# A change to a kernel

A Trainium2 kernel in raw Bass. Each change is traced through the code before it is run; then its result is given, and at the end why.

## The inputs

The reference program's inputs, by name, type and shape:

~~~text
L0_attn_a_u: float32 [1, 2048, 128]
L0_attn_a_W_in: float32 [770, 128]
L0_attn_a_conv_w: float32 [512, 4]
L0_attn_a_conv_b: float32 [512]
L0_attn_a_dt_bias: float32 [2]
L0_attn_a_A_log: float32 [2]
L0_attn_a_D: float32 [2]
L0_attn_a_norm_w: float32 [256]
L0_attn_a_W_out: float32 [128, 256]
L0_attn_b_w_qkv_w: float32 [384, 128]
L0_attn_b_w_qkv_b: float32 [384]
L0_attn_b_w_out_w: float32 [128, 128]
L0_attn_b_w_out_b: float32 [128]
L0_ffn_gate_w: float32 [128, 8]
L0_ffn_gate_b: float32 [8]
L0_ffn_w1: float32 [8, 128, 512]
L0_ffn_b1: float32 [8, 512]
L0_ffn_w2: float32 [8, 512, 128]
L0_ffn_b2: float32 [8, 128]
~~~

## The kernel

This version passes the check below. Parts that the changes do not touch are left out, as marked.

~~~python
from contextlib import ExitStack
import numpy as np
import concourse.bass as bass
from concourse import mybir
ALU = mybir.AluOpType
ACT = mybir.ActivationFunctionType
AX = mybir.AxisListType
F32 = mybir.dt.float32
BF16 = mybir.dt.bfloat16
P = 128
D = 128
BANK = 512
EPS = 1e-5
BIG = 1e30
HEADS, DH = 16, 8
# ... lines 16 to 22 left out
def constants(nc, ctx, S):
    sb = lambda name, shape: ctx.enter_context(nc.sbuf_tensor(name, shape, F32))
    S.ident = sb("ident", [P, P])
    S.upper = sb("upper", [P, P])
    S.cap = sb("cap", [P, P])
    S.ones = sb("ones", [P, P])
    S.headmask = sb("headmask", [P, HEADS])
    filled = ctx.enter_context(nc.semaphore("const_filled"))
    built = ctx.enter_context(nc.semaphore("const_built"))
    with nc.Block() as block:
        @block.gpsimd
        def _(pool):
            nc.gpsimd.memset(S.ident[:], 0.0)
# ... lines 36 to 39 left out
            nc.gpsimd.affine_select(out=S.ident[:], in_=S.ident[:], compare_op=ALU.not_equal, fill=1.0,
# ... lines 41 to 48 left out
            nc.gpsimd.affine_select(out=S.headmask[:], in_=S.headmask[:], compare_op=ALU.is_ge, fill=0.0, base=0,
                                    pattern=[[-DH, HEADS]], channel_multiplier=1).then_inc(built, 1)
            pool.wait_ge(built, 3)
            nc.gpsimd.affine_select(out=S.headmask[:], in_=S.headmask[:], compare_op=ALU.is_ge, fill=0.0, base=DH - 1,
                                    pattern=[[DH, HEADS]], channel_multiplier=-1).then_inc(built, 1)
            pool.wait_ge(built, 4)
class Norm:
    def __init__(self, nc, ctx, tag, S):
        sem = lambda n: ctx.enter_context(nc.semaphore(f"{tag}_{n}"))
        self.S = S
        self.stats_done, self.chain, self.var_ready = sem("stats_done"), sem("stat_chain"), sem("var_ready")
        self.sqrt_done, self.normed = sem("sqrt_done"), sem("normed")
        self.turned, self.stored = sem("turned"), sem("hT_stored")
    def all(self):
        return [self.stats_done, self.chain, self.var_ready, self.sqrt_done, self.normed, self.turned, self.stored]
    def vector(self, v, NT):
        S = self.S
# ... lines 66 to 77 left out
        step(v.tensor_scalar(a(5), a(2), 1.0 / D, EPS, ALU.mult, ALU.add))
        v.scalar_tensor_tensor(a(6), a(4), 0.25, a(5), ALU.mult, ALU.add).then_inc(self.var_ready, 1)
        v.wait_ge(self.sqrt_done, 1)
        step(v.reciprocal(a(0), a(7)))
# ... lines 82 to 84 left out
        for b in (1, 3):
            v.wait_ge(self.turned, 4 * (b + 1))
            v.tensor_copy(S.hT[:, b * BANK:(b + 1) * BANK], S.ps[:, b * BANK:(b + 1) * BANK]).then_inc(self.stored, 1)
    def scalar(self, act, NT):
        S = self.S
        act.wait_ge(self.var_ready, 1)
        act.activation(S.sm[:, 7, 0:NT], S.sm[:, 6, 0:NT], ACT.Sqrt).then_inc(self.sqrt_done, 1)
        for b in (0, 2):
            act.wait_ge(self.turned, 4 * (b + 1))
            act.copy(S.hT[:, b * BANK:(b + 1) * BANK], S.ps[:, b * BANK:(b + 1) * BANK]).then_inc(self.stored, 1)
    def tensor(self, pe, NT):
        S = self.S
        for t in range(NT):
            pe.wait_ge(self.normed, t + 1)
            pe.transpose(S.ps[:, bass.ds(t * P, P)], S.hn[:, t, :], S.ident[:]).then_inc(self.turned, 1)
        pe.wait_ge(self.stored, NT * P // BANK)
def mamba(nc, ctx, S, A):
    with ExitStack() as own:
        sb = lambda name, shape: own.enter_context(nc.sbuf_tensor(name, shape, F32))
        sem = lambda name: ctx.enter_context(nc.semaphore("m_" + name))
        NT, T, H, G = S.NT, S.T, 2, 4
        w_in = sb("w_in", [P, A["w_in"].shape[1]])
        w_mo = sb("w_mo", [P, H, D])
# ... lines 108 to 130 left out
        names = ("xin_ready xin_stored z_ready z_stored dt_ready dt_stored dt_chain pad_zero conv_step act_chain silu_done "
                 "cs_ready cs_stored dec_done wdt_done uda_done csb_ready ec_done arg_done exp_done turned xt_stored g_ready "
                 "mix_done y_ready y_done ds_ready state_done yn_chain ssq_done rms_sqrt yn_done ygt_ready ygt_stored "
                 "o_ready res_done diag_done sumsq const_done").split()
        s = {n: sem(n) for n in names}
        ps = S.ps
        block = own.enter_context(nc.Block())
        @block.sync
        def _(sp):
# ... lines 140 to 148 left out
        def _(pe):
# ... lines 150 to 173 left out
            def chunk(c, u):
                tk = bass.ds(c * P, P)
                for k in range(3):
                    ins = pe.transpose(ps[:, u * BANK + k * P:u * BANK + (k + 1) * P], xc[:, k, tk], S.ident[:])
                ins.then_inc(s["turned"], 1)
# ... lines 179 to 202 left out
            for i in range(NT // 2):
                for u in range(2):
                    t = i * 2 + u
                    pe.wait_ge(s["yn_done"], t + 1)
                    for h in range(H):
                        ins = pe.transpose(ps[:, u * BANK + h * P:u * BANK + (h + 1) * P],
                                           y[:, t, h * P:(h + 1) * P], S.ident[:])
                    ins.then_inc(s["ygt_ready"], 1)
                    pe.wait_ge(s["ygt_stored"], t + 1)
                    for h in range(H):
                        ins = pe.matmul(ps[:, (2 + u) * BANK:(2 + u) * BANK + D], ygT[:, u, h, :], w_mo[:, h, :],
# ... lines 214 to 217 left out
        def _(act):
            norm.scalar(act, NT)
            for n in range(G * 4):
                g, c = n // 4, n % 4
                act.wait_ge(s["xin_ready"], n + 1)
                act.copy(xp[:, g, 3 + c * BANK:3 + (c + 1) * BANK],
# ... lines 224 to 240 left out
            def chunk(c, u):
                act.wait_ge(s["turned"], c + 1)
                act.copy(xt[:, u, :], ps[:, u * BANK:u * BANK + 3 * P]).then_inc(s["xt_stored"], 1)
# ... lines 244 to 262 left out
        def _(pool):
# ... lines 264 to 266 left out
            for h in range(H):
                ins = nc.gpsimd.tensor_scalar(diagD[:, h, :], S.ident[:], rows[:, 2, h:h + 1], None, ALU.mult)
            ins.then_inc(s["const_done"], 1)
        @block.vector
        def _(v):
# ... lines 272 to 351 left out
            link(v.reciprocal(S.sm[:, 3, 0:NT], S.sm[:, 1, 0:NT]))
# ... lines 353 to 355 left out
            with v.Fori(0, NT // 2) as i:
                for u in range(2):
                    t = i * 2 + u
                    v.wait_ge(s["o_ready"], t + 1)
                    v.tensor_tensor(S.x[:, t, :], S.x[:, t, :], ps[:, (2 + u) * BANK:(2 + u) * BANK + D],
                                    ALU.add).then_inc(s["res_done"], 1)
            v.wait_ge(s["res_done"], NT)
def moe_semaphores(nc, ctx):
    sem = lambda n: ctx.enter_context(nc.semaphore("moe_" + n))
    names = ("loaded gate_ready gate_chain top_done top_diff exp_done comb_done combt_ready combt_stored "
             "bias_ready acc_init iota_done h_ready hid_ready y_ready y_added stored w_loaded "
             "w1_loaded_0 w1_loaded_1 w2_loaded_0 w2_loaded_1 gate").split()
    return {n: sem(n) for n in names}
def moe(nc, S, A, tag, s, norm, out=None):
    with ExitStack() as own:
        sb = lambda name, shape, dt=F32: own.enter_context(nc.sbuf_tensor(f"{tag}_{name}", shape, dt))
        NT, T, E, FB = S.NT, S.T, 8, 4
        NC = T // BANK
        w1 = sb("w1", [P, 2, FB * P])
        w2 = sb("w2", [P, 2, FB, D])
        b1 = sb("b1", [P, E * FB])
        b2 = sb("b2", [E, D])
# ... lines 378 to 389 left out
        ps = S.ps
# ... lines 391 to 393 left out
        def _(sp):
# ... lines 395 to 413 left out
        def _(pool):
            nc.gpsimd.iota(iot[:], pattern=[[0, NT], [1, E]], base=0, channel_multiplier=0,
                           allow_small_or_imprecise_dtypes=True).then_inc(s["iota_done"], 1)
        @block.tensor
        def _(pe):
# ... lines 419 to 439 left out
            for t in range(NT):
                pe.transpose(ps[0:E, bass.ds(t * P, P)], comb[:, t, :], S.ident[:]).then_inc(s["combt_ready"], 1)
# ... lines 442 to 448 left out
            def expert(i, u, last=False):
                e = i * 2 + u
                pe.wait_ge(s[f"w2_loaded_{u}"], i * 16 + 16)
                for c in range(NC):
# ... lines 453 to 455 left out
                    elif not last:
# ... lines 457 to 464 left out
            expert(E // 2 - 1, 1, last=True)
        @block.scalar
        def _(act):
# ... lines 468 to 470 left out
            for c in range(NC):
                act.wait_ge(s["combt_ready"], 4 * (c + 1))
                act.copy(combT[:, c * BANK:(c + 1) * BANK], ps[0:E, c * BANK:(c + 1) * BANK]).then_inc(
                    s["combt_stored"], 1)
            act.wait_ge(s["w_loaded"], 16)
            def gelus(e, c, first=False):
# ... lines 477 to 480 left out
                act.sem_inc(s["gate"], 1)
# ... lines 482 to 491 left out
        def _(v):
# ... lines 493 to 513 left out
            step(v.reciprocal(S.sm[:, 3, 0:NT], S.sm[:, 2, 0:NT]))
# ... lines 515 to 518 left out
            for c in range(NC):
                v.wait_ge(s["bias_ready"], 4 * (c + 1))
                v.tensor_tensor(acc[:, 4 * c:4 * c + 4, :], acc[:, 4 * c:4 * c + 4, :],
                                ps[:, c * BANK:(c + 1) * BANK].rearrange("p (t d) -> p t d", d=D),
                                ALU.add).then_inc(s["acc_init"], 1)
            v.wait_ge(s["acc_init"], NC)
            v.sem_inc(s["y_added"], 1)
# ... lines 526 to 543 left out
def attention(nc, ctx, S, A):
    with ExitStack() as own:
        NT, T = S.NT, S.T
        NCH = T // BANK
        sb = lambda name, shape, dt=F32: own.enter_context(nc.sbuf_tensor("at_" + name, shape, dt))
        sem = lambda name: ctx.enter_context(nc.semaphore("at_" + name))
        qT = sb("qT", [P, T])
        kT = sb("kT", [P, T])
        V = sb("V", [P, NT, HEADS, DH + 1])
        wo = sb("wo", [P, D])
        count = sb("count", [P, NT * HEADS])
        parts = nc.dram_tensor("qk_parts", (2, HEADS, PARTS, DH, T), BF16, kind="Internal").ap()
        project_qkv(nc, ctx, S, A, qT, kT, V, wo, parts)
        select_and_mix(nc, ctx, S, parts, V, count)
        redo(nc, ctx, S, qT, kT, V, count)
        project_out(nc, ctx, S, A, wo)
def project_qkv(nc, ctx, S, A, qT, kT, V, wo, parts):
    with ExitStack() as own:
        NT, T = S.NT, S.T
        NCH = T // BANK
        sb = lambda name, shape, dt=F32: own.enter_context(nc.sbuf_tensor("qk_" + name, shape, dt))
        wqk = sb("wqk", [P, 2, P])
        bqk = sb("bqk", [P, 2])
        wv = sb("wv", [P, D])
        bv = sb("bv", [P, D])
        bo = sb("bo", [P, D])
# ... lines 570 to 572 left out
        s = {n: ctx.enter_context(nc.semaphore("qk_" + n)) for n in
             "loaded ready_a ready_v stored_a stored_v v_ready v_stored res high_done left_done_0 left_done_1 mid_done low_done_0 low_done_1 kept_in_dram".split()}
        ps = S.ps
        block = own.enter_context(nc.Block())
        @block.sync
        def _(sp):
            sp.dma_start(wqk[:], A["wqk"]).then_inc(s["loaded"], 16)
            sp.dma_start(bqk[:], A["bqk"]).then_inc(s["loaded"], 16)
            sp.dma_start(wv[:], A["wv"]).then_inc(s["loaded"], 16)
            sp.dma_start(bv[:], A["bv"].partition_broadcast(P)).then_inc(s["loaded"], 16)
            sp.dma_start(wo[:], A["w_o"]).then_inc(s["loaded"], 16)
            sp.dma_start(bo[:], A["b_o"].partition_broadcast(P)).then_inc(s["loaded"], 16)
            for k, done in enumerate(("high_done", "mid_done", "low_done")):
                for side in range(2):
                    if k < 2:
                        sp.wait_ge(s[done], side + 1)
                    else:
                        sp.wait_ge(s[f"{done}_{side}"], 1)
                    sp.dma_start(parts[side, :, k, :, :], part[:, side, k, :]).then_inc(s["kept_in_dram"], 16)
            sp.wait_ge(s["kept_in_dram"], 16 * 2 * PARTS)
        items = [(side, c) for side in range(2) for c in range(NCH)]
        @block.tensor
        def _(pe):
            norm.tensor(pe, NT)
            pe.wait_ge(s["loaded"], 96)
            for n, (side, c) in enumerate(items):
                who = "a" if c % 2 == 0 else "v"
                if n >= NCH:
                    pe.wait_ge(s["stored_" + who], n // NCH * 2 - 1 + c // 2)
                pe.matmul(ps[:, c * BANK:(c + 1) * BANK], wqk[:, side, :], S.hT[:, c * BANK:(c + 1) * BANK],
                          start=True, stop=True).then_inc(s["ready_" + who], 1)
            for t in range(NT):
                pe.matmul(ps[:, 4 * BANK + t * D:4 * BANK + (t + 1) * D], S.hT[:, t * P:(t + 1) * P], wv[:],
                          start=True, stop=True).then_inc(s["v_ready"], 1)
        @block.scalar
        def _(act):
            norm.scalar(act, NT)
            act.wait_ge(s["loaded"], 96)
            for n, (side, c) in enumerate(items):
                if c % 2 == 0:
                    act.wait_ge(s["ready_a"], n // NCH * 2 + c // 2 + 1)
                    act.activation((qT, kT)[side][:, c * BANK:(c + 1) * BANK], ps[:, c * BANK:(c + 1) * BANK],
                                   ACT.Identity,
                                   bias=bqk[:, side:side + 1]).then_inc(s["stored_a"], 1)
            for side in range(2):
                act.wait_ge(s["stored_a"], NCH // 2 * (side + 1))
                act.wait_ge(s["stored_v"], NCH // 2 * (side + 1))
                act.copy(part[:, side, 0, :], (qT, kT)[side][:]).then_inc(s["high_done"], 1)
            for side in range(2):
                act.wait_ge(s[f"left_done_{side}"], 1)
                act.copy(part[:, side, 1, :], left[:, side, :]).then_inc(s["mid_done"], 1)
        @block.gpsimd
        def _(pool):
            nc.gpsimd.memset(V[:, :, :, DH:DH + 1], 1.0)
            pool.wait_ge(s["high_done"], 2)
            nc.gpsimd.tensor_tensor(left[:, 1, :], kT[:], part[:, 1, 0, :], ALU.subtract).then_inc(s["left_done_1"], 1)
            pool.wait_ge(s["mid_done"], 2)
            nc.gpsimd.tensor_tensor(part[:, 1, 2, :], left[:, 1, :], part[:, 1, 1, :],
                                    ALU.subtract).then_inc(s["low_done_1"], 1)
        @block.vector
        def _(v):
            norm.vector(v, NT)
            v.wait_ge(s["loaded"], 96)
            v.tensor_tensor(S.x[:], S.x[:], S.hn[:], ALU.add).then_inc(s["res"], 1)
            v.wait_ge(s["res"], 1)
            v.tensor_tensor(S.x[:], S.x[:], bo[:].unsqueeze(1).to_broadcast([P, NT, D]), ALU.add).then_inc(s["res"], 1)
            for n, (side, c) in enumerate(items):
                if c % 2 == 1:
                    v.wait_ge(s["ready_v"], n // NCH * 2 + c // 2 + 1)
                    v.tensor_scalar((qT, kT)[side][:, c * BANK:(c + 1) * BANK], ps[:, c * BANK:(c + 1) * BANK],
                                    bqk[:, side:side + 1], None,
                                    ALU.add).then_inc(s["stored_v"], 1)
            v.wait_ge(s["high_done"], 1)
            v.tensor_tensor(left[:, 0, :], qT[:], part[:, 0, 0, :], ALU.subtract).then_inc(s["left_done_0"], 1)
            for c in range(NCH):
                v.wait_ge(s["v_ready"], 4 * (c + 1))
                v.tensor_tensor(V[:, 4 * c:4 * c + 4, :, 0:DH],
                                ps[:, (4 + c) * BANK:(5 + c) * BANK].rearrange("p (t h d) -> p t h d", h=HEADS, d=DH),
                                bv[:].rearrange("p (h d) -> p h d", d=DH).unsqueeze(1).to_broadcast(
                                    [P, 4, HEADS, DH]), ALU.add).then_inc(s["v_stored"], 1)
            v.wait_ge(s["mid_done"], 1)
            v.tensor_tensor(part[:, 0, 2, :], left[:, 0, :], part[:, 0, 1, :], ALU.subtract).then_inc(
                s["low_done_0"], 1)
def ge(eng, sem, value):
    if not (isinstance(value, int) and value <= 0):
        eng.wait_ge(sem, value)
def select_and_mix(nc, ctx, S, parts, V, count):
    with ExitStack() as own:
# ... lines 661 to 666 stand in the diff
        SEG = T // SEGS
        sb = lambda name, shape, dt=F32: own.enter_context(nc.sbuf_tensor("sm_" + name, shape, dt))
        qh = sb("qh", [ROWS, 2, T], BF16)
        kh = sb("kh", [ROWS, 2, T], BF16)
        sc = sb("sc", [P, 4, T])
        ex = sb("ex", [P, 4, T])
        side = sb("side", [P, 2, T], mybir.dt.bfloat16)
        drop = sb("drop", [P, 2, T], BF16)
        low = sb("low", [P, 2, T])
        pr = sb("pr", [P, 2, T])
        pT = sb("pT", [P, 2, T])
        cand = sb("cand", [P, 2, SEGS * 8])
        tops = sb("tops", [P, 2, ROUNDS, 8])
        nmax = sb("nmax", [P, 4, 1])
        rank = sb("rank", [P, 2, 1])
# ... lines 682 to 693 stand in the diff
        def tile(it, j):
            return it * BODY + j, (it % 2) * BODY + j, it // 2
        def at(start, size):
            return slice(start, start + size) if isinstance(start, int) else bass.ds(start, size)
        def run(eng, step, first=0, last=0):
            for j in range(BODY):
                step(0, j)
            with eng.Fori(1, N // BODY - 1) as it:
                for j in range(BODY):
                    step(it, j)
            for j in range(BODY):
                step(N // BODY - 1, j)
        def before(it, j, k):
            if j >= k:
                return it, j - k
            if isinstance(it, int) and it == 0:
                return None
            return it - 1, j - k + BODY
        def after(it, j, k):
            if j + k < BODY:
                return it, j + k
            if isinstance(it, int) and it == N // BODY - 1:
                return None
            return it + 1, j + k - BODY
        @block.sync
        def _(sp):
            def load(h, slot):
                for a in range(PARTS):
                    r = slice(a * PARTS * DH, (a + 1) * PARTS * DH)
                    qa = parts[0, at(h, 1), a, :, :].to_broadcast([PARTS, DH, T])
                    kb = parts[1, at(h, 1), :, :, :].rearrange("o b d t -> (o b d) t")
                    sp.dma_start(qh[r, at(slot, 1), :], qa).then_inc(s["head_loaded"], 16)
                    sp.dma_start(kh[r, at(slot, 1), :], kb).then_inc(s["head_loaded"], 16)
            load(0, 0)
            sp.wait_ge(s["head_loaded"], 16 * 2 * PARTS)
            sp.sem_inc(s["head_ready"], 1)
            load(1, 1)
            sp.wait_ge(s["head_loaded"], 2 * 16 * 2 * PARTS)
            sp.sem_inc(s["head_ready"], 1)
            with sp.Fori(1, HEADS // 2) as i:
                for u in range(2):
                    h = i * 2 + u
                    sp.wait_ge(s["s_ready"], (i * 2 - 1 + u) * NT)
                    load(h, u)
                    sp.wait_ge(s["head_loaded"], (h + 1) * 16 * 2 * PARTS)
                    sp.sem_inc(s["head_ready"], 1)
        @block.gpsimd
        def _(pool):
            nc.gpsimd.iota(iota8[:], pattern=[[1, 8]], base=0, channel_multiplier=0,
                           allow_small_or_imprecise_dtypes=True).then_inc(s["iota"], 1)
            def below(it, j):
                n = tile(it, j)[0]
                pool.wait_ge(s["side_done"], n + 1)
                pool.wait_ge(s["exp_done"], n + 1)
                ge(pool, s["next_done"], n - 1)
                nc.gpsimd.tensor_tensor(low[:, j % 2, :], ex[:, j % 4, :], side[:, j % 2, :],
                                        ALU.mult).then_inc(s["low_done"], 1)
            def keep(it, j):
                n = tile(it, j)[0]
                pool.wait_ge(s["dropped"], n + 1)
# ... lines 754 to 760 stand in the diff
                    keep(*old)
            run(pool, step)
            keep(N // BODY - 1, BODY - 1)
        @block.tensor
        def _(pe):
            qf = qh[:].rearrange("r u t -> r (u t)")
            kf = kh[:].rearrange("r u t -> r (u t)")
            vf = V[:].rearrange("p t h d -> p t (h d)")
            def scores(it, j):
                n, qt, h = tile(it, j)
                if j == 0:
                    pe.wait_ge(s["head_ready"], h + 1)
                ge(pe, s["sc_stored"], n)
                for c in range(NCH):
                    ins = pe.matmul(ps[:, c * BANK:(c + 1) * BANK], qf[:, at((h % 2) * T + qt * P, P)],
                                    kf[:, at((h % 2) * T + c * BANK, BANK)], start=True, stop=True)
                ins.then_inc(s["s_ready"], 1)
            def turn(it, j, groups):
                n = tile(it, j)[0]
                pe.wait_ge(s["kept"], n + 1)
                for b in groups:
                    if b == 0:
                        ge(pe, s["pt_stored"], n * (NCH - 1))
                    elif b == 1:
                        ge(pe, s["pt_stored_v"], n)
                    else:
                        pe.wait_ge(s["pt_stored"], n * (NCH - 1) + b - 1)
                    for k in range(4):
                        kb = b * 4 + k
                        ins = pe.transpose(ps[:, (4 + b % 2) * BANK + k * P:(4 + b % 2) * BANK + (k + 1) * P],
# ... lines 791 to 825 stand in the diff
                n = tile(it, j)[0]
                act.wait_ge(s["s_ready"], n + 1)
                ge(act, s["side_done"], n - 3)
                act.copy(sc[:, j % 4, :], ps[:, 0:T]).then_inc(s["sc_stored"], 1)
            def exps(it, j):
                n = tile(it, j)[0]
                act.wait_ge(s["max_ready"], n + 1)
                ge(act, s["kept"], n - 3)
                act.activation(ex[:, j % 4, :], sc[:, j % 4, :], ACT.Exp, scale=SCALE,
                               bias=nmax[:, j % 4, :]).then_inc(s["exp_done"], 1)
            def signs(it, j):
                n = tile(it, j)[0]
                act.wait_ge(s["pivot_ready"], n + 1)
                ge(act, s["low_done"], n - 1)
                act.activation(side[:, j % 2, :], sc[:, j % 4, :], ACT.Sign, scale=-1.0,
                               bias=tops[:, j % 2, ROUNDS - 1, 7:8],
                               accum_out=above[:, j % 4, :]).then_inc(s["side_done"], 1)
            def signs_kept(it, j):
                n = tile(it, j)[0]
                act.wait_ge(s["kth_done"], n + 1)
                ge(act, s["kept"], n - 1)
                ge(act, s["dropped"], n)
                act.sem_inc(s["gate"], 1)
                act.activation(drop[:, j % 2, :], ex[:, j % 4, :], ACT.Sign, scale=-(1.0 + 2.0 ** -23),
                               bias=kth[:, j % 2, :], accum_out=count[:, at(n, 1)]).then_inc(s["dropped"], 1)
            def move_turned(it, j, groups):
                n = tile(it, j)[0]
                ge(act, s["mixed"], n - 1)
                for b in groups:
                    act.wait_ge(s["turned"], n * NCH + b + 1)
# ... lines 856 to 866 stand in the diff
                    copy_scores(*nxt)
                if old:
                    move_turned(*old, range(1, NCH - 1))
                signs(it, j)
                old = before(it, j, 1)
                if old:
                    signs_kept(*old)
            run(act, step)
# ... lines 875 to 881 stand in the diff
                return v.max(cand[:, j % 2, k * 8:(k + 1) * 8], sc[:, j % 4, k:T:SEGS])
            def select(it, j):
                n = tile(it, j)[0]
                nxt = after(it, j, 1)
                if nxt:
                    v.wait_ge(s["sc_stored"], n + 2)
                    v.sem_inc(s["gate"], 1)
                c, todo = cand[:, j % 2, :], list(range(SEGS)) if nxt else []
                base = 2 * ROUNDS * j
                for r in range(ROUNDS):
                    top = tops[:, j % 2, r, :]
                    v.max(top, c).then_inc(s["chain"], 1)
                    if todo:
                        ins = seg_max(nxt[1], todo.pop(0))
                    v.wait_ge(s["chain"], base + 2 * r + 1)
                    if r == 0:
                        v.tensor_scalar(nmax[:, j % 4, :], tops[:, j % 2, 0, 0:1], -SCALE, None,
                                        ALU.mult).then_inc(s["max_ready"], 1)
                    if r < ROUNDS - 1:
                        v.match_replace(c, top, c, LOWEST).then_inc(s["chain"], 1)
                    else:
                        v.sem_inc(s["chain"], 1)
                        v.sem_inc(s["pivot_ready"], 1)
                    if todo:
                        ins = seg_max(nxt[1], todo.pop(0))
                    if r < ROUNDS - 1:
                        v.wait_ge(s["chain"], base + 2 * r + 2)
                while todo:
                    ins = seg_max(nxt[1], todo.pop(0))
                if nxt:
                    ins.then_inc(s["seg_done"], 1)
            def find(it, j, old):
                n = tile(it, j)[0]
                if old:
                    invert(*old)
                v.wait_ge(s["side_done"], n + 1)
                v.tensor_scalar(rank[:, j % 2, :], above[:, j % 4, :], 0.5, TOPK - 1 - (T + 1) / 2.0, ALU.mult,
                                ALU.add).then_inc(s["rank_done"], 1)
                v.wait_ge(s["low_done"], n + 1)
                v.sem_inc(s["gate"], 1)
                v.max(nextT[:, j % 2, :], low[:, j % 2, :]).then_inc(s["next_done"], 1)
                if old:
                    output(*old)
                v.wait_ge(s["next_done"], n + 1)
                v.scalar_tensor_tensor(pick[:, j % 2, :], iota8[:], rank[:, j % 2, :], nextT[:, j % 2, :],
# ... lines 927 to 940 stand in the diff
                v.wait_ge(s["turned"], n * NCH + NCH)
                ge(v, s["mixed"], n - 1)
                v.tensor_scalar(pT[:, j % 2, (NCH - 1) * BANK:], ps[:, 5 * BANK:6 * BANK], -1.0, 0.0, ALU.mult,
                                ALU.max).then_inc(s["pt_stored_v"], 1)
            v.wait_ge(s["iota"], 1)
            v.wait_ge(s["sc_stored"], 1)
            for k in range(SEGS):
                ins = seg_max(0, k)
            ins.then_inc(s["seg_done"], 1)
            def step(it, j):
                if j == 0 :
                    v.sem_clear(s["chain"])
                n = tile(it, j)[0]
                v.wait_ge(s["seg_done"], n + 1)
                v.sem_inc(s["gate"], 1)
# ... lines 956 to 968 stand in the diff
                output(last, j)
def redo(nc, ctx, S, qT, kT, V, count):
    with ExitStack() as own:
        NT, T = S.NT, S.T
        NCH, NB = T // BANK, T // P
        N = NT * HEADS
        HALVES = N // P
        SCALE = 1.0 / float(np.sqrt(DH))
        I32 = mybir.dt.int32
        sb = lambda name, shape, dt=F32: own.enter_context(nc.sbuf_tensor("re_" + name, shape, dt))
        bad = sb("bad", [P, N])
        flag = sb("flag", [P, HALVES])
        row = sb("row", [1, 2, N])
        per = sb("per", [1, HEADS])
        flag_i = sb("flag_i", [1, N], I32)
        order_i = sb("order_i", [1, N], I32)
        per_i = sb("per_i", [1, HEADS], I32)
        qs = sb("qs", [P, P])
        sc = sb("sc", [P, T])
        rest = sb("rest", [P, T])
        ex = sb("ex", [P, T])
        pr = sb("pr", [P, T])
        pT = sb("pT", [P, T])
        tops = sb("tops", [P, TOPK // 8, 8])
        nmax = sb("nmax", [P, 1])
        den = sb("den", [P, 1])
        rden = sb("rden", [P, 1])
        names = ("bad_done flag_sum flag_done rows_ready rows_done ints_done redone qs_ready s_ready sc_stored chain "
                 "max_ready exp_done kept turned pt_stored mixed rden_done gate").split()
        s = {n: ctx.enter_context(nc.semaphore("re_" + n)) for n in names}
        ps = S.ps
        block = own.enter_context(nc.Block())
        def each_flagged(eng, body):
            eng.wait_ge(s["ints_done"], 4)
            with eng.Fori(0, HEADS) as h:
                with eng.If(eng.value_load(per_i[0:1, bass.ds(h, 1)], min_val=0, max_val=NT) > 0):
                    with eng.Fori(0, NT) as qt:
                        n = h * NT + qt
                        with eng.If(eng.value_load(flag_i[0:1, bass.ds(n, 1)], min_val=0, max_val=1) > 0):
                            k = eng.value_load(order_i[0:1, bass.ds(n, 1)], min_val=0, max_val=N - 1)
                            eng.wait_ge(s["redone"], k + 1)
                            eng.sem_inc(s["gate"], 1)
                            body(qt, h, k)
        @block.gpsimd
        def _(pool):
            def body(qt, h, k):
                nc.gpsimd.tensor_tensor(qs[:], qT[:, bass.ds(qt * P, P)],
                                        S.headmask[:, bass.ds(h, 1)].to_broadcast([P, P]),
                                        ALU.mult).then_inc(s["qs_ready"], 1)
            each_flagged(pool, body)
        @block.tensor
        def _(pe):
            vf = V[:].rearrange("p t h d -> p t (h d)")
            pe.wait_ge(s["bad_done"], 1)
            for i in range(HALVES):
                ins = pe.matmul(ps[:, i:i + 1], bad[:, i * P:(i + 1) * P], S.ones[:, 0:1], start=True, stop=True)
            ins.then_inc(s["flag_sum"], 1)
            pe.wait_ge(s["flag_done"], 1)
            for i in range(HALVES):
                pe.matmul(ps[0:1, BANK + i * P:BANK + (i + 1) * P], flag[:, i:i + 1], S.ident[:], start=True, stop=True)
                for k in range(i + 1):
                    ins = pe.matmul(ps[0:1, 2 * BANK + i * P:2 * BANK + (i + 1) * P], flag[:, k:k + 1],
                                    S.upper[:] if k == i else S.ones[:], start=(k == 0), stop=(k == i))
            ins.then_inc(s["rows_ready"], 1)
            def body(qt, h, k):
                pe.wait_ge(s["qs_ready"], k + 1)
                for c in range(NCH):
                    ins = pe.matmul(ps[:, c * BANK:(c + 1) * BANK], qs[:], kT[:, c * BANK:(c + 1) * BANK],
                                    start=True, stop=True)
                ins.then_inc(s["s_ready"], 1)
                pe.wait_ge(s["kept"], k + 1)
                for b in range(NB):
                    ins = pe.transpose(ps[:, b * P:(b + 1) * P], pr[:, b * P:(b + 1) * P], S.ident[:])
                ins.then_inc(s["turned"], 1)
                pe.wait_ge(s["pt_stored"], k + 1)
                for b in range(NB):
                    ins = pe.matmul(ps[:, 6 * BANK:6 * BANK + DH], pT[:, b * P:(b + 1) * P],
                                    vf[:, b, bass.ds(h * (DH + 1), DH)], start=(b == 0), stop=(b == NB - 1))
                ins.then_inc(s["mixed"], 1)
            each_flagged(pe, body)
        @block.scalar
        def _(act):
            def body(qt, h, k):
                act.wait_ge(s["s_ready"], k + 1)
                act.copy(sc[:], ps[:, 0:T]).then_inc(s["sc_stored"], 1)
                act.wait_ge(s["max_ready"], k + 1)
                act.activation(ex[:], sc[:], ACT.Exp, scale=SCALE, bias=nmax[:]).then_inc(s["exp_done"], 1)
                act.wait_ge(s["turned"], k + 1)
                act.copy(pT[:], ps[:, 0:T]).then_inc(s["pt_stored"], 1)
            each_flagged(act, body)
        @block.vector
        def _(v):
# ... lines 1061 to 1072 left out
            v.sem_inc(s["redone"], 1)
            v.tensor_copy(per_i[:], per[:]).then_inc(s["ints_done"], 1)
            def body(qt, h, k):
                v.sem_clear(s["chain"])
                v.wait_ge(s["sc_stored"], k + 1)
                v.sem_inc(s["gate"], 1)
# ... lines 1079 to 1085 left out
                v.scalar_tensor_tensor(pr[:], rest[:], LOWEST, ex[:], ALU.is_le, ALU.mult,
                                       accum_out=den[:]).then_inc(s["kept"], 1)
                v.wait_ge(s["kept"], k + 1)
                v.reciprocal(rden[:], den[:]).then_inc(s["rden_done"], 1)
                v.wait_ge(s["rden_done"], k + 1)
                v.wait_ge(s["mixed"], k + 1)
                v.sem_inc(s["gate"], 1)
                v.tensor_scalar(S.hT[:, bass.ds(qt * D + h * DH, DH)], ps[:, 6 * BANK:6 * BANK + DH], rden[:], None,
                                ALU.mult).then_inc(s["redone"], 1)
            each_flagged(v, body)
def project_out(nc, ctx, S, A, wo):
    with ExitStack() as own:
        NT, T = S.NT, S.T
        s = {n: ctx.enter_context(nc.semaphore("po_" + n)) for n in "turned stored ready added".split()}
        aT = own.enter_context(nc.sbuf_tensor("po_aT", [P, T], F32))
        ps = S.ps
        block = own.enter_context(nc.Block())
        @block.tensor
        def _(pe):
            for t in range(NT):
                pe.transpose(ps[:, t * P:(t + 1) * P], S.hT[:, t * P:(t + 1) * P], S.ident[:]).then_inc(s["turned"], 1)
            for t in range(NT):
                if t % 4 == 0:
                    pe.wait_ge(s["stored"], t // 4 + 1)
                pe.matmul(ps[:, 4 * BANK + t * D:4 * BANK + (t + 1) * D], aT[:, t * P:(t + 1) * P], wo[:], start=True,
                          stop=True).then_inc(s["ready"], 1)
        @block.scalar
        def _(act):
            for b in range(4):
                act.wait_ge(s["turned"], 4 * (b + 1))
                act.copy(aT[:, b * BANK:(b + 1) * BANK], ps[:, b * BANK:(b + 1) * BANK]).then_inc(s["stored"], 1)
        @block.vector
        def _(v):
            for b in range(4):
                v.wait_ge(s["ready"], 4 * (b + 1))
                v.tensor_tensor(S.x[:, 4 * b:4 * b + 4, :], S.x[:, 4 * b:4 * b + 4, :],
                                ps[:, (4 + b) * BANK:(5 + b) * BANK].rearrange("p (t d) -> p t d", d=D),
# ... lines 1123 to 1126 left out
def program(nc, ins, out, stages):
    S, A = Shared(), ins
    S.T = A["u"].shape[0]
    S.NT = S.T // P
    with ExitStack() as ctx:
        sb = lambda name, shape: ctx.enter_context(nc.sbuf_tensor(name, shape, F32))
        S.x = sb("x", [P, S.NT, D])
        S.hn = sb("hn", [P, S.NT, D])
        S.hT = sb("hT", [P, S.T])
        S.st = sb("st", [P, S.NT, 6])
        S.sm = sb("sm", [P, 8, S.NT])
        S.ps = ctx.enter_context(nc.psum_tensor("ps", [P, 8 * BANK], F32))
        S.x_loaded = ctx.enter_context(nc.semaphore("x_loaded"))
        S.m_loaded = ctx.enter_context(nc.semaphore("m_loaded"))
# ... lines 1141 to 1152 left out
def clear(nc, sems):
    with nc.Block() as block:
        @block.gpsimd
        def _(pool):
            for sem in sems:
                pool.sem_clear(sem)
def write_out(nc, ctx, S, out):
    stored = ctx.enter_context(nc.semaphore("stored"))
    with nc.Block() as block:
        @block.sync
        def _(sp):
            sp.dma_start(out.rearrange("(t p) d -> p t d", p=P), S.x[:]).then_inc(stored, 16)
            sp.wait_ge(stored, 16)
def kernel(**inputs):
# ... lines 1167 to 1172 left out
    qkv = i["L0_attn_b_w_qkv_w"].reshape(HEADS, 3, DH, D).transpose(3, 1, 0, 2).reshape(D, 3, HEADS * DH)
    bias = i["L0_attn_b_w_qkv_b"].reshape(HEADS, 3, DH).transpose(0, 2, 1).reshape(HEADS * DH, 3)
    arrays = {
        "u": u.reshape(-1, D),
# ... lines 1177 to 1201 left out
    out = nc.dram_tensor("out_x", (u.shape[1], D), _mybir.dt.float32, kind="ExternalOutput").ap()
# ... lines 1203 to 1206 left out
~~~

## The check

Each version is built for the chip and then run in the instruction-level simulator with its race detector on. The run must end, and the outputs must be finite and agree with the reference within bounds. A version can fail by a data race, a semaphore race, a deadlock, NaN or inf, wrong values, a read of memory that it has not written, or a refusal by the build. The simulator fills memory that was never written with NaN and refuses most reads of bytes that still belong to an earlier tile. The race detector takes semaphore waits and drains, with what follows from them, as order. Queue order serves between TensorE's matmuls and transposes, except in the row-tile case below; on another engine it does not order a compute instruction's write after an earlier compute instruction's read, whatever the distance. It also counts as data races, when nothing orders them, two engines on one PSUM bank and 32-partition quadrant, reads included; two matmuls from different row tiles of one tiling mode into one bank and quadrant; and two Pool instructions in which different Q7 cores both read or both write the same 16 partitions, the cores being counted from each operand's start partition. A wait on an engine's compute instruction covers its earlier compute instructions. Most reads of SBUF or PSUM bytes last written under another tensor's name are refused, padding included.

## Change 1, to the kernel above

~~~diff
--- before.py
+++ after.py
@@ -661,6 +661,7 @@
         NT, T = S.NT, S.T
         NCH, NB = T // BANK, T // P
         SCALE = 1.0 / float(np.sqrt(DH))
+        HALF = NT // 4
         BODY = NT // 2
         ROWS = PARTS * PARTS * DH
         N = NT * HEADS
@@ -682,12 +683,14 @@
         nextT = sb("nextT", [P, 2, 8])
         pick = sb("pick", [P, 2, 8])
         kth = sb("kth", [P, 2, 1])
+        vh = sb("vh", [P, 2, NB, DH + 1])
+        outT = sb("outT", [DH + 1, P])
         rden = sb("rden", [P, 2, 1])
         above = sb("above", [P, 4, 1])
         iota8 = sb("iota8", [P, 8])
         attn = S.hT
         names = ("head_loaded head_ready s_ready sc_stored seg_done max_ready exp_done pivot_ready side_done low_done chain "
-                 "rank_done next_done kth_done dropped kept turned pt_stored pt_stored_v mixed rden_done attn_done gate iota").split()
+                 "rank_done next_done kth_done dropped kept turned pt_stored pt_stored_v v_ready mixed out_stored out_turned rden_done attn_done gate iota").split()
         s = {n: ctx.enter_context(nc.semaphore("sm_" + n)) for n in names}
         ps = S.ps
         block = own.enter_context(nc.Block())
@@ -754,7 +757,15 @@
                 ge(pool, s["turned"], (n - 1) * NCH)
                 nc.gpsimd.tensor_tensor(pr[:, j % 2, :], ex[:, j % 4, :], drop[:, j % 2, :],
                                         ALU.mult).then_inc(s["kept"], 1)
+            def copy_v(it, half):
+                n, _, h = tile(it, half * HALF)
+                ge(pool, s["mixed"], n - HALF if isinstance(n, int) and n < BODY else n - BODY + HALF)
+                pool.sem_inc(s["gate"], 1)
+                nc.gpsimd.tensor_copy(vh[:, half, :, :], V[:].rearrange("p t h d -> p t (h d)")[:, :, at(h * (DH + 1), DH + 1)]).then_inc(
+                    s["v_ready"], 1)
             def step(it, j):
+                if j % HALF == 1:
+                    copy_v(it, j // HALF)
                 below(it, j)
                 old = before(it, j, 1)
                 if old:
@@ -791,35 +802,48 @@
                                            pr[:, j % 2, kb * P:(kb + 1) * P], S.ident[:])
                     ins.then_inc(s["turned"], 1)
             def mix(it, j):
-                n, qt, h = tile(it, j)
+                n = tile(it, j)[0]
+                if j % HALF == 0:
+                    pe.wait_ge(s["v_ready"], it * (BODY // HALF) + j // HALF + 1)
                 pe.wait_ge(s["pt_stored"], n * (NCH - 1) + NCH - 1)
                 pe.wait_ge(s["pt_stored_v"], n + 1)
-                ge(pe, s["attn_done"], n - 1)
+                ge(pe, s["out_stored"], n)
                 for kb in range(NB):
-                    ins = pe.matmul(ps[:, (6 + j % 2) * BANK:(6 + j % 2) * BANK + DH + 1],
-                                    pT[:, j % 2, kb * P:(kb + 1) * P], vf[:, kb, at(h * (DH + 1), DH + 1)],
-                                    start=(kb == 0), stop=(kb == NB - 1))
+                    ins = pe.matmul(ps[0:DH + 1, 6 * BANK:6 * BANK + P], vh[:, j // HALF, kb, :],
+                                    pT[:, j % 2, kb * P:(kb + 1) * P], start=(kb == 0), stop=(kb == NB - 1))
                 ins.then_inc(s["mixed"], 1)
+            def turn_back(it, j):
+                n = tile(it, j)[0]
+                pe.wait_ge(s["out_stored"], n + 1)
+                ge(pe, s["attn_done"], n)
+                pe.sem_inc(s["gate"], 1)
+                pe.transpose(ps[:, 7 * BANK:7 * BANK + DH + 1], outT[:], S.ident[0:DH + 1, 0:DH + 1]).then_inc(
+                    s["out_turned"], 1)
             EARLY, LATE = range(NCH // 2), range(NCH // 2, NCH)
             scores(0, 0)
             scores(0, 1)
             def step(it, j):
-                nxt, new, old = after(it, j, 2), before(it, j, 3), before(it, j, 4)
+                nxt, new, old, out = after(it, j, 2), before(it, j, 3), before(it, j, 4), before(it, j, 6)
                 if old:
                     turn(*old, LATE)
                 if nxt:
                     scores(*nxt)
+                if out:
+                    turn_back(*out)
                 if new:
                     turn(*new, EARLY)
                 if old:
                     mix(*old)
             run(pe, step)
             last = N // BODY - 1
+            turn_back(last, BODY - 6)
             for j in range(BODY - 4, BODY):
                 turn(last, j, LATE)
                 if j + 1 < BODY:
                     turn(last, j + 1, EARLY)
+                turn_back(last, j - 1)
                 mix(last, j)
+            turn_back(last, BODY - 1)
         @block.scalar
         def _(act):
             def copy_scores(it, j):
@@ -856,11 +880,19 @@
                     act.activation(pT[:, j % 2, b * BANK:(b + 1) * BANK],
                                    ps[:, (4 + b % 2) * BANK:(5 + b % 2) * BANK], ACT.Relu,
                                    scale=-1.0).then_inc(s["pt_stored"], 1)
+            def store_out(it, j):
+                n = tile(it, j)[0]
+                act.wait_ge(s["mixed"], n + 1)
+                ge(act, s["out_turned"], n)
+                act.copy(outT[:], ps[0:DH + 1, 6 * BANK:6 * BANK + P]).then_inc(s["out_stored"], 1)
             copy_scores(0, 0)
             copy_scores(0, 1)
             def step(it, j):
                 nxt, old = after(it, j, 2), before(it, j, 3)
                 exps(it, j)
+                out = before(it, j, 5)
+                if out:
+                    store_out(*out)
                 if old:
                     move_turned(*old, range(1))
                 if nxt:
@@ -875,7 +907,10 @@
             last = N // BODY - 1
             signs_kept(last, BODY - 1)
             for j in (BODY - 3, BODY - 2, BODY - 1):
+                store_out(last, j - 2)
                 move_turned(last, j, range(NCH - 1))
+            store_out(last, BODY - 2)
+            store_out(last, BODY - 1)
         @block.vector
         def _(v):
             def seg_max(j, k):
@@ -927,14 +962,14 @@
                                        ALU.is_equal, ALU.mult, accum_out=kth[:, j % 2, :]).then_inc(s["kth_done"], 1)
             def invert(it, j):
                 n = tile(it, j)[0]
-                v.wait_ge(s["mixed"], n + 1)
-                v.reciprocal(rden[:, j % 2, :], ps[:, (6 + j % 2) * BANK + DH:(6 + j % 2) * BANK + DH + 1]).then_inc(
+                v.wait_ge(s["out_turned"], n + 1)
+                v.reciprocal(rden[:, j % 2, :], ps[:, 7 * BANK + DH:7 * BANK + DH + 1]).then_inc(
                     s["rden_done"], 1)
             def output(it, j):
                 n, qt, h = tile(it, j)
                 v.wait_ge(s["rden_done"], n + 1)
                 v.sem_inc(s["gate"], 1)
-                v.tensor_scalar(attn[:, at(qt * D + h * DH, DH)], ps[:, (6 + j % 2) * BANK:(6 + j % 2) * BANK + DH],
+                v.tensor_scalar(attn[:, at(qt * D + h * DH, DH)], ps[:, 7 * BANK:7 * BANK + DH],
                                 rden[:, j % 2, :], None, ALU.mult).then_inc(s["attn_done"], 1)
             def move_last(it, j):
                 n = tile(it, j)[0]
@@ -956,13 +991,16 @@
                 select(it, j)
                 old = before(it, j, 1)
                 if old:
-                    find(*old, before(it, j, 4))
+                    find(*old, before(it, j, 6))
                 old = before(it, j, 3)
                 if old:
                     move_last(*old)
             run(v, step)
             last = N // BODY - 1
-            find(last, BODY - 1, (last, BODY - 4))
+            find(last, BODY - 1, (last, BODY - 6))
+            for j in (BODY - 5, BODY - 4):
+                invert(last, j)
+                output(last, j)
             for j in (BODY - 3, BODY - 2, BODY - 1):
                 move_last(last, j)
                 invert(last, j)
~~~

### Trace

1. The diff, in order:
   - `HALF = NT // 4`.
   - New SBUF tensors `vh` [128,2,16,9] and `outT` [9,128]; new semaphores `v_ready`, `out_stored`, `out_turned`.
   - Pool: `copy_v` at j%HALF==1 fills a `vh` slot and waits on `mixed`.
   - PE: `mix` writes ps[0:9] in bank 6 from `vh` and waits on `v_ready` and `out_stored`. `turn_back` transposes `outT` into bank 7. Both loop and tail gain `turn_back` calls.
   - ACT: `store_out` copies bank 6 to `outT`, with new tail calls.
   - DVE: `invert` and `output` read bank 7, the lag goes from 3 tiles to 5 behind `find`, and the tail gains a loop over j=3,4.

2. Sizes. Four PSUM banks hold T, so T=2048, NT=16, NCH=4, BODY=8, HALF=4, N=256, 32 trips. `vh` adds 1152 bytes and `outT` 512 bytes per partition. Visible tensors: shared and constants 27584, attention 27136, the large ones here 147456, together 202176. Small tensors and the new ones bring this to about 205000, against about 212992 usable by the Trainium skill's SBUF page. Growth is small and the margin is above 5 KiB.

3. Operands. `mix` has stationary [128,9], moving [128,128] and output [9,128] in one bank. `turn_back` has input [9,128], identity [9,9] and output [128,9]. ACT reads PSUM and writes fp32 SBUF, while Pool touches only SBUF. Row 8 of `outT` is the denominator from the ones column of `V`, so after the turn it lies at column DH, where `reciprocal` reads. These are legal and consistent.

4. Can `copy_v` overwrite a slot still being read? For trip it, half k, n=8it+4k. The slot's former users are n-8..n-5, so `mixed` must reach n-4. Both branches give n-4: trip 0 gives -4 and 0 (skipped), trip 1 gives 4 and 8, trip 31 gives 244 and 248. `mix` at j=0 and j=4 waits for 2it+1 and 2it+2. `V` was finished in an earlier block. This closes.

5. Bank 6 and `outT`. `mix(n)` waits `out_stored` ≥ n, so ACT has read tile n-1. `store_out(n)` waits `mixed` ≥ n+1 and `out_turned` ≥ n, so the transpose of n-1 has read `outT`. Bank 7: `turn_back(n)` waits `out_stored` ≥ n+1 and `attn_done` ≥ n, so DVE's reads of tile n-1 are over. `invert(n)` waits `out_turned` ≥ n+1. The rewrite of `rden` slot j%2 follows `output(n-2)` through that same `attn_done` wait. No unordered access appears.

6. Did the removed DVE wait on `mixed` guard anything else? `pT` has its own wait `mixed` ≥ n-1 in `move_last` and `move_turned`. `tops`, `nmax`, `kth` and `nextT` are covered by `side_done` waits in `find`. That removal uncovers nothing.

7. Steady-state order at global step m.
   - PE: LATE(m-4), scores(m+2), turn_back(m-6), EARLY(m-3), mix(m-4).
   - ACT: exps(m), store_out(m-5), move b0 of m-3, copy_scores(m+2), the rest of the moves, signs(m), signs_kept(m-1).
   - DVE: select(m), invert(m-6), output(m-6), move_last(m-3).
   
   turn_back(m-6) needs store_out(m-6), from ACT step m-1, and output(m-7), from DVE step m-1. EARLY(m-3) needs move_last(m-4) from DVE step m-1, which needs LATE(m-4), issued earlier in this PE step. DVE's invert(m-6) needs turn_back(m-6), which sits before EARLY. mix(m-4) needs store_out(m-5), which needs turn_back(m-6), also earlier. The loop advances. At m=6, tile 0 is turned after its store at m=5.

8. Tail counts. After step 255, PE has mixed through 251 and turned back through 249. ACT has stored through 250. DVE has output through 249 and run move_last through 252, so `pt_stored_v`=253. Tail calls cover 250..255 on PE, 251..255 on ACT and 250..255 on DVE. Coverage is complete; order remains.

9. Tail order. PE issues turn_back(250). Then j=4: LATE(252), EARLY(253), turn_back(251), mix(252). EARLY(253) has b=1 waiting `pt_stored_v` ≥ 253, which is met. turn_back(251) needs store_out(251), the first store of ACT's tail, and output(250) from `find(last, BODY - 1, (last, BODY - 6))`. Both arrive. `out_turned` is now 252.

10. PE at j=5: LATE(253), then `turn(last, j + 1, EARLY)`, which is tile 254. Its b=1 branch is `ge(pe, s["pt_stored_v"], n)` with n=254. The 254th increment comes only from move_last(253). Where does DVE issue it? After `find`, DVE runs `for j in (BODY - 5, BODY - 4): invert; output`, tiles 251 and 252, and only then `move_last(last, j)` with j=5, tile 253.

11. invert(251) passes with `out_turned`=252. invert(252) waits `v.wait_ge(s["out_turned"], n + 1)`, which is 253. That increment is turn_back(252), PE's `turn_back(last, j - 1)` at j=5, issued after EARLY(254). So PE waits for `pt_stored_v`=254 before turn_back(252), while DVE waits for `out_turned`=253 before move_last(253). Could ACT free either? It increments neither semaphore. Queues issue in order, so the cycle has no exit. The steady loop escapes it because turn_back there precedes EARLY; the tail puts it after.

12. No race or bad operand was found before this point. The cycle depends on no timing: it is met on every schedule at the end of the last trip, with 254 against 253 on one side and 253 against 252 on the other. The forecast is a hang in the tail of `select_and_mix`.

Verdict before the run: it deadlocks (chance of passing: 3 in 100).

### Result

The version deadlocked.

~~~text
DeadlockException: Deadlock detected!
simulate(): machine quiescent with 16 timeline(s) still parked — deadlock:
  Core 0: DVE waits for PE, PE waits for DVE.
  The program has branches, so an instruction said to be still to come may never run.
  Core 0: DVE is stuck at I-6588 (Reciprocal, kernel.py:966): sm_out_turned (Sem224) is 252 and must be >= 253. PE I-4079 (Matmult, kernel.py:820) would add 1, but comes 5 instructions after I-4072, where PE is stuck; 3 more instructions would add to it.
  Core 0: PE is stuck at I-4072 (Matmult, kernel.py:801): sm_pt_stored_v (Sem220) is 253 and must be >= 254. DVE I-6594 (TensorScalarPtr, kernel.py:978)
~~~

## Trying a fix

Steps 10 and 11 found this cycle: PE is stuck at `sm_pt_stored_v` 253 of 254, in EARLY(254), and DVE's Reciprocal, invert(252), at `sm_out_turned` 252 of 253. The repair must issue `turn_back(last, j - 1)` before the next EARLY, the loop's own order.

~~~diff
--- before.py
+++ after.py
@@ -840,7 +840,7 @@
             for j in range(BODY - 4, BODY):
                 turn(last, j, LATE)
+                turn_back(last, j - 1)
                 if j + 1 < BODY:
                     turn(last, j + 1, EARLY)
-                turn_back(last, j - 1)
                 mix(last, j)
             turn_back(last, BODY - 1)
~~~

At j=5 turn_back(252) needs store_out(252), which follows move_turned(253) and thus LATE(253), issued earlier, and output(251), already reachable. DVE then passes invert(252) and issues move_last(253), freeing EARLY(254). The same order closes for 253 to 255, and all counts stay equal. No wait is removed, so bank 6, bank 7 and `outT` keep their guards. The remaining risk is a fault that the hang hid, in the tail or in later blocks. Chance of passing: 91 in 100.

The patched version passed the check.

The pass confirms that the tail now drains and that no second fault stood behind the hang in the simulator; the patched version was not run on a chip. The patch cures the cycle with no wait added or removed. It gives up only the tail's EARLY turns ahead of `turn_back`. "The repair must issue" is too strong: DVE issuing `move_last` of 253 before `invert` of 252 would also break this cycle. By itself that would not be enough: `invert` of 253 would then wait for `turn_back` of 253, behind the EARLY turn of 255 that waits for `move_last` of 254. That `move_last` would have to come before `invert` of 253 as well.

## Why change 1 failed

The rule comes from the code and the message: a wait blocks everything behind it in its in-order instruction stream. Before the change, DVE's tail waited for `mixed`, and the `mix` call it needed for a tile stood ahead of the PE turn that waited for the next `move_last`. The Trainium skill's hang guide names unsatisfiable semaphore waits as a cause of hangs, so a chip would hang too (not run).

The trace in hindsight. Steps 10 and 11 decided it, and they hold. Step 8's starting counts recount correctly: move_last through 252 gives 253, turn-back through 249. Step 7's walk of the loop holds, and the patched version gives the tail the loop's order of calls on PE. Step 11's reason for the loop's escape is wrong as the sole reason: in the loop DVE issues `move_last` of m-4 one step before `invert` of m-6, so EARLY of m-3 does not depend on `turn_back` of m-6 and this cycle would be absent in either PE order. DVE's tail, by contrast, puts `invert` of 251 and 252 ahead of `move_last` of 253. It keeps the new tensors, the `vh` waits and the bank 6 and 7 handshakes, so its pass supports steps 2 to 6 as far as the simulator goes. No deciding step rested on left-out lines.

To carry over. When a change adds a stage to a software pipeline and writes its drain by hand, run the tail calls of each engine side by side with real counts, and check that no call waits for an increment that another engine issues only after a wait that depends, directly or through a third engine, on a later call of this engine.
